# A change to a kernel

A Trainium2 kernel in Tile for eight cores. Each change is traced through the code before it is run; then its result is given, and at the end why.

## The inputs

From the reference program:

~~~python
kernel_name = 'mk_decoder_preln_d1_seqx_r4_095a4c'
~~~

The reference program's inputs, by name, type and shape, before any split over the cores:

~~~text
x: bfloat16 [4, 1024, 256]
ctx_1024: bfloat16 [4, 77, 256]
L0_attn_qkv_w: bfloat16 [768, 256]
L0_attn_qkv_b: bfloat16 [768]
L0_attn_out_w: bfloat16 [256, 256]
L0_attn_out_b: bfloat16 [256]
L0_xattn_Wq: bfloat16 [256, 256]
L0_xattn_bq: bfloat16 [256]
L0_xattn_Wk: bfloat16 [256, 256]
L0_xattn_bk: bfloat16 [256]
L0_xattn_Wv: bfloat16 [256, 256]
L0_xattn_bv: bfloat16 [256]
L0_xattn_Wo: bfloat16 [256, 256]
L0_xattn_bo: bfloat16 [256]
L0_ffn_W_router: bfloat16 [256, 8]
L0_ffn_b_router: bfloat16 [8]
L0_ffn_W1: bfloat16 [8, 256, 1024]
L0_ffn_b1: bfloat16 [8, 1024]
L0_ffn_W2: bfloat16 [8, 1024, 256]
L0_ffn_b2: bfloat16 [8, 256]
~~~

## The kernel

This version passes the check below. Parts that the changes do not touch are left out, as marked.

~~~python
import ml_dtypes
import numpy as np
import concourse.bass as bass
from concourse import mybir
from concourse.kernels.custom_comms.mesh import tile_mesh_allgather_device
from contextlib import ExitStack
BF = mybir.dt.bfloat16
F32 = mybir.dt.float32
AF = mybir.ActivationFunctionType
OP = mybir.AluOpType
AX = mybir.AxisListType
D, H, DH = 256, 16, 16
S, SQ, CTX = 1024, 512, 77
NE, FF = 8, 1024
I32 = mybir.dt.int32
ET = mybir.EngineType
PSUM = bass.MemoryType.PSUM
CHUNKS = ((0, 256), (256, 256))
def input_shard_spec():
    return {
        "x": (("core_a", "core_b"), None, None),
        "ctx_1024": (("core_a", "core_b"), None, None),
    }
# ... lines 24 to 48 left out
    dist = np.abs(il[:, None] - il[None, :]).astype(np.float32)
# ... lines 50 to 53 left out
def kernel(tc, ins, outs):
    nc = tc.nc
    ins = {k: v[:] for k, v in ins.items()}
# ... lines 57 to 65 left out
    def nosync(a, b):
        tc.add_manual_dep(a.ins, b.ins.name, mybir.DependencyInfo(mybir.DependencyClass.NoSync, mybir.DependencyReason.DATA), reason="order")
    def sync(a, b):
        tc.add_manual_dep(a.ins, b.ins.name, mybir.DependencyInfo(mybir.DependencyClass.Sync, mybir.DependencyReason.DATA), reason="order")
    with ExitStack() as es:
        cst = es.enter_context(tc.tile_pool(name="cst", bufs=1))
        wk = es.enter_context(tc.tile_pool(name="wk", bufs=2))
        pp = es.enter_context(tc.tile_pool(name="pp", bufs=6))
        pa = es.enter_context(ExitStack())
        ps2 = pa.enter_context(tc.tile_pool(name="ps2", bufs=3, space=PSUM))
        ps1 = pa.enter_context(tc.tile_pool(name="ps1", bufs=1, space=PSUM))
        late = {}
        class Te:
            chain = False
            last = None
            def _do(self, f, a, k):
                i = f(*a, **k)
                if self.chain and self.last is not None:
                    nosync(i, self.last)
                self.last = i if self.chain else None
                self.tail = i
                return i
            def matmul(self, *a, **k):
                return self._do(nc.tensor.matmul, a, k)
            def transpose(self, *a, **k):
                return self._do(nc.tensor.transpose, a, k)
        te = Te()
        class Dv:
            chain = False
            last = None
            def __getattr__(self, name):
                f = getattr(nc.vector, name)
                def g(*a, **k):
                    i = f(*a, **k)
                    if self.chain and self.last is not None:
                        nosync(i, self.last)
                    self.last = i if self.chain else None
                    return i
                return g
        dv = Dv()
        def C(shape, dt, name, tag=None):
            return cst.tile(shape, dt, name=name, tag=tag or name)
        def big(shape, dt, name):
            return ps2.tile(shape, dt, name=name, tag="sp")
        def pt(shape, dt, name):
            return ps1.tile(shape, dt, name=name, tag="ps1")
        def ac(shape, dt, name):
            return ps1.tile(shape, dt, name=name, tag="acc")
        def bv(shape, dt, name):
            return late["v"].tile(shape, dt, name=name, tag="bv")
        def bs(shape, dt, name):
            return late["v"].tile(shape, dt, name=name, tag="bs")
        def bm(shape, dt, name):
            return late["m"].tile(shape, dt, name=name, tag="bm")
        def by(shape, dt, name):
            return late["m"].tile(shape, dt, name=name, tag="by")
        flip = [0]
        def mix(shape, dt, name):
            flip[0] ^= 1
            return (pt if flip[0] else ac)(shape, dt, name)
        def order(insts):
            for a, b in zip(insts, insts[1:]):
                nosync(b, a)
            return insts[-1]
        c_tri = nc.inline_tensor(bf(np.triu(np.ones((128, 128)), 1)), name="c_tri")
        c_io = nc.inline_tensor(bf(np.tile(np.arange(1, 129), (128, 1))), name="c_io")
# ... lines 132 to 153 left out
        disti = C([128, 128], I32, "disti")
        dist = C([128, 128], F32, "dist")
        last_pool = order([
            nc.gpsimd.iota(disti[:], [[1, 128]], base=0, channel_multiplier=-1),
# ... lines 158 to 161 left out
        di = dv.scalar_tensor_tensor(dist[:], disti[:], -1.0, disti[:], OP.mult, OP.max)
        wqT = C([128, 2, H, 32], BF, "wqT")
        wkT = C([128, 2, H, 32], BF, "wkT")
        wvT = C([128, 2, H, DH], BF, "wvT")
        vaug = C([128, 8, H, 32], BF, "vaug", "share_b")
        nc.gpsimd.memset(wqT[:, :, :, 16:32], 0.0)
        nc.gpsimd.memset(wkT[:, :, :, 16:32], 0.0)
        nc.gpsimd.memset(vaug[:, :, :, 16:32], 1.0)
        mhalf = C([128, 4], F32, "mhalf")
        dv.memset(mhalf[:], -0.5)
        def rsqrt(mv, n, tag):
            y = wk.tile([128, n], F32, name=tag + "y", tag="rs_y")
            dv.tensor_scalar(y[:], mv[:, :, 1], 1e-5, None, OP.add)
            nc.gpsimd.tensor_tensor(y[:], y[:], mhalf[:, 0:n], OP.pow)
            return y
        def layernorm_steps(src, n, name, ps, norm, evac, dstT, after=None, first=None, xn=None, gap=0):
            st = wk.tile([128, n, 6], F32, name=name + "_st", tag="ln_st")
            mv = wk.tile([128, n, 2], F32, name=name + "_mv", tag="ln_mv")
            for i in range(n):
                a = dv.bn_stats(st[:, i, :], src(i))
                if after is not None:
                    nosync(a, after)
            for i in range(n):
                dv.bn_aggr(mv[:, i, :], st[:, i, :])
            rs = rsqrt(mv, n, name)
            if "s" in norm:
                nb = wk.tile([128, n], F32, name=name + "_nb", tag="ln_nb")
                dv.scalar_tensor_tensor(nb[:], mv[:, :, 0], -1.0, rs[:], OP.mult, OP.mult)
            if xn is None:
                xn = wk.tile([128, n, D], BF, name=name + "_xn", tag="ln_xn")
            last = None
            for _ in range(gap):
                yield last
            for i in range(n):
                if norm[i] == "v":
                    last = dv.tensor_scalar(xn[:, i, :], src(i), mv[:, i, 0:1], rs[:, i : i + 1], OP.subtract, OP.mult)
                else:
                    nc.scalar.activation(xn[:, i, :], src(i), AF.Identity, bias=nb[:, i : i + 1], scale=rs[:, i : i + 1])
            for _ in range(gap):
                yield last
            for j, e in enumerate(evac):
                p = ps([128, 2, 256], BF, name + "_T")
                for k in range(2):
                    i = 2 * j + k
                    for c in range(2):
                        t = te.transpose(p[:, c, 128 * k : 128 * k + 128], xn[:, i, 128 * c : 128 * c + 128], ident[:])
                        if first is not None:
                            nosync(t, first)
                (dv.tensor_copy if e == "v" else nc.scalar.copy)(dstT[:, :, 256 * j : 256 * j + 256], p[:])
                yield last
        def layernorm(*a, **k):
            for last in layernorm_steps(*a, **k):
                pass
            return last
        warm = C([128, 512], BF, "warm")
        dv.memset(warm[:], 1.0)
        def warm_up(n, after=None):
            wps = ac([128, 512], F32, "wps")
            for _ in range(n):
                m = te.matmul(wps[:], warm[:, 0:128], warm[:], start=True, stop=True)
                if after is not None:
                    nosync(m, after)
        warm_up(6)
        ex = C([128, H, 128], BF, "ex")
        def ex_heads(t):
            for h in range(4 * t, 4 * t + 4):
                nc.scalar.activation(ex[:, h, :], dist[:], AF.Exp, scale=-(0.5**h))
        ex_heads(0)
        for c in range(2):
            p = big([128, 6 * 128], BF, "wT")
            for i in range(6):
                te.transpose(p[:, 128 * i : 128 * i + 128], wqkv[:, i, 128 * c : 128 * c + 128], ident[:])
            pv = p[:].rearrange("p (h w e) -> p h w e", h=H, w=3)
            nc.scalar.copy(wqT[:, c, :, 0:16], pv[:, :, 0, :])
            nc.scalar.copy(wkT[:, c, :, 0:16], pv[:, :, 1, :])
            nc.scalar.copy(wvT[:, c], pv[:, :, 2, :])
        qcol = C([128, 4], F32, "qcol")
        vcolb = C([128, 4], BF, "vcolb")
        p = pt([128, 32], BF, "rqT")
        rqt = te.transpose(p[:], rq[0:32, :], ident[0:32, 0:32])
        nc.scalar.copy(qcol[:], p[:, 0:4])
        nc.scalar.copy(vcolb[:], p[:, 4:8])
        qT = C([128, 4, SQ], BF, "qT", "share_c")
        kT = C([128, 4, 2, 512], BF, "kT", "share_a")
        xnT = C([128, 2, S], BF, "xnT", "share_d")
        def prep_q(t, lo=0, n=512, ps=None):
            p = (ps or pt)([128, n], F32, "qp")
            for c in range(2):
                te.matmul(p[:], wqT[:, c, 4 * t : 4 * t + 4, :].rearrange("p h e -> p (h e)"), xnT[:, c, lo : lo + n], start=c == 0, stop=c == 1)
            dv.scalar_tensor_tensor(qT[:, t, lo : lo + n], p[:], qcol[:, t : t + 1], qtab[:, lo : lo + n], OP.add, OP.add)
        def prep_k(t, hf, lo=0, n=512, ps=None):
            p = (ps or pt)([128, n], F32, "kp")
            for c in range(2):
                te.matmul(p[:], wkT[:, c, 4 * t : 4 * t + 4, :].rearrange("p h e -> p (h e)"), xnT[:, c, 512 * hf + lo : 512 * hf + lo + n], start=c == 0, stop=c == 1)
            dv.scalar_tensor_tensor(kT[:, t, hf, lo : lo + n], ktab[:, hf, lo : lo + n], slope[:, t : t + 1], p[:], OP.mult, OP.add)
        def prep_v(kb, ps=None, cp=None):
            p = (ps or pt)([128, 2, 256], F32, "vp")
            for i in range(2):
                for c in range(2):
                    te.matmul(p[:, i, :], xnT[:, c, 128 * (kb + i) : 128 * (kb + i) + 128], wvT[:, c].rearrange("p h e -> p (h e)"), start=c == 0, stop=c == 1)
            (cp or dv.tensor_copy)(vaug[:, kb : kb + 2, :, 0:16], p[:].rearrange("p i (h e) -> p i h e", h=H))
        rows = C([128, 128], BF, "rows")
# ... lines 264 to 271 left out
        wrt = C([128, 2, NE], BF, "wrt")
        b2t = C([NE, D], BF, "b2t")
        tri = C([128, 128], BF, "tri")
        iota1 = C([128, 128], BF, "iota1")
# ... lines 276 to 280 left out
        zero1 = C([1, 128], BF, "zero1")
# ... lines 282 to 328 left out
        bvc = lambda c: colsb[:, 68 + c : 69 + c]
        def late_weights(pt, cp):
            wop = C([128, 2, 4, 4, 32], BF, "wop")
            nc.gpsimd.memset(wop[:], 0.0)
# ... lines 333 to 397 left out
            for c in range(2):
                te.matmul(p[:], bvc(c), xWoT[:, c, :], start=c == 0, stop=c == 1)
            dv.tensor_tensor(c2[:], p[:], bo1[:], OP.add)
            yield
            p = pt([CTX, D], F32, "vop")
            for c in range(2):
                te.matmul(p[:], ctxT[:, c, :], nT[:, c, :], start=c == 0, stop=False)
            te.matmul(p[:], ones1[:, 0:CTX], c2[:], start=False, stop=True)
            cp(vo[:], p[:])
            yield
        warm_up(7, rqt)
        ln_a = layernorm(lambda i: xt[:, i, :], 4, "ln1a", mix, "vvvv", "vs", xnT[:, :, 0:512], after=di, first=rqt)
        prep_q(0, 0, 256, pt)
        prep_k(0, 0, 0, 256, ac)
        def ln_other():
            return layernorm_steps(lambda i: xt[:, 4 + i, :], 4, "ln1b", pt, "vvvv", "vv", xnT[:, :, 512:1024], after=ln_a)
        attT = C([128, 4, SQ], BF, "attT")
        N = 32
        batches = [(0, t, 2 * hf + b) for hf in range(2) for t in range(2) for b in range(2)]
        batches += [(ch, t, b) for ch in range(2) for t in range(4) for b in range(4) if ch or t > 1]
        live = {}
        accs = {}
        oraws = {}
        def scores(n):
            ch, t, b = batches[n]
            q0 = 256 * ch
            sps = [big([128, 2, 2, 256], F32, "sp") for _ in range(2)]
            for kk in range(2):
                kb = 2 * b + kk
                for j in range(4):
                    r = 32 * j
                    te.matmul(sps[j // 2][:, j % 2, kk, :], kT[r : r + 32, t, kb // 4, 128 * (kb % 4) : 128 * (kb % 4) + 128], qT[r : r + 32, t, q0 : q0 + 256], start=True, stop=True, skip_group_check=True)
            live[n] = sps
        def exps(n):
            ch, t, b = batches[n]
            out = []
            for pr, sp in enumerate(live[n]):
                pe = pp.tile([128, 2, 2, 256], BF, name="pe")
                a = nc.scalar.activation(pe[:], sp[:], AF.Exp, scale=0.25)
                out.append(pe)
            live[n] = out
            return a
        def diagonal(n):
            ch, t, b = batches[n]
            for pr, pe in enumerate(live[n]):
                for kk in range(2):
                    o = 128 * (2 * b + kk) - 256 * ch
                    if 0 <= o < 256:
                        h0 = 4 * t + 2 * pr
                        (nc.gpsimd, dv)[pr].tensor_tensor(pe[:, :, kk, o : o + 128], pe[:, :, kk, o : o + 128], ex[:, h0 : h0 + 2, :], OP.mult)
        def pv(n):
            ch, t, b = batches[n]
            pair = ch == 0 and t < 2
            if b == 0 and (ch, t) != (0, 1):
                accs[0] = ps1.tile([128, 2, 256], F32, name="acc", tag="acc")
                if pair:
                    te.matmul(accs[0][:].rearrange("p i q -> p (i q)"), zero1[:], warm[0:1, :], start=True, stop=False, skip_group_check=True)
            acc = accs[0]
            reg = t if pair else 0
            pes = live.pop(n)
            for kk in range(2):
                kb = 2 * b + kk
                for j in range(4):
                    te.matmul(acc[32 * j : 32 * j + 32, reg, :], vaug[:, kb, 4 * t + j, :], pes[j // 2][:, j % 2, kk, :], start=kb == 0 and not pair, stop=kb == 7, skip_group_check=True)
            if b == 3:
                oraw = wk.tile([128, 256], BF, name="oraw")
                dv.tensor_copy(oraw[:], acc[:, reg, :])
                oraws[4 * ch + t] = oraw
        def dummy(n):
            for _ in range(n):
                te.matmul(accs[0][:, 1, :], warm[:, 0:128], warm[:, 0:256], start=False, stop=False, skip_group_check=True)
        def norm_a(g):
            p = pt([128, 8], F32, "lp")
            for i in range(2):
                te.matmul(p[:, 4 * i : 4 * i + 4], oraws[g][:, 128 * i : 128 * i + 128], selb[:], start=True, stop=True)
            rl = wk.tile([128, 8], F32, name="rl")
            dv.tensor_scalar(rl[:], p[:], 1e-30, 0.0, OP.subtract, OP.max)
            dv.reciprocal(rl[:], rl[:])
            rlb = wk.tile([128, 2, 4, 32], BF, name="rlb")
            dv.tensor_copy(rlb[:], rl[:].rearrange("p (n j) -> p n j", n=2).unsqueeze(3).to_broadcast([128, 2, 4, 32]))
            oraws[g] = (oraws[g], rlb)
        def norm_b(g):
            oraw, rlb = oraws.pop(g)
            p = pt([128, 256], F32, "rb")
            for i in range(2):
                te.matmul(p[:, 128 * i : 128 * i + 128], rlb[:, i].rearrange("p j e -> p (j e)"), ident[:], start=True, stop=True)
            ch, t = divmod(g, 4)
            dv.tensor_tensor(attT[:, t, 256 * ch : 256 * ch + 256], oraw[:], p[:], OP.mult)
        def attention(first, main, dum):
            te.chain = True
            scores(0)
            for n in range(N + 2):
                dv.chain = n >= 8
                if n < N:
                    a = exps(n)
                    if n == 0:
                        late_loads(a)
                if n >= 10 and n % 4 == 2:
                    norm_a(n // 4 - 1)
                if n >= 11 and n % 4 == 3 and n != 19:
                    norm_b(n // 4 - 1)
                if n == 8:
                    norm_a(0)
                if n == 9:
                    norm_b(0)
                for f in first.get(n, ()):
                    f()
                if n >= 2:
                    pv(n - 2)
                for f in main.get(n, ()):
                    f()
                if n + 1 < N:
                    dummy(dum(n))
                    scores(n + 1)
                if n < N:
                    diagonal(n)
            te.chain = dv.chain = False
            te.end = te.tail
            norm_a(7)
            norm_b(7)
        res = C([128, 4, D], F32, "res")
        class Chunk:
            pass
        def middle(k, ps, norm, gap):
            q = Chunk()
            chunks[k] = q
            t0 = 2 * k
            p = ps([128, 2, D], F32, "op")
            for i in range(2):
                tsl = slice(256 * k + 128 * i, 256 * k + 128 * i + 128)
                for t in range(4):
                    te.matmul(p[:, i, :], attT[:, t, tsl], woT[:, t].rearrange("p c o -> p (c o)"), start=t == 0, stop=False)
                te.matmul(p[:, i, :], ones1[:], outr[:], start=False, stop=True)
                dv.tensor_tensor(res[:, t0 + i, :], p[:, i, :], xt[:, t0 + i, :], OP.add)
                if gap and i == 0:
                    yield
            xn2T = C([128, 2, 256], BF, "xn2T%d" % k)
            yield from layernorm_steps(lambda i: res[:, t0 + i, :], 2, "ln2", ps, norm, "v", xn2T[:], gap=gap)
            p = ps([128, 2, CTX], F32, "xs")
            for i in range(2):
                tsl = slice(128 * i, 128 * i + 128)
                for c in range(2):
                    te.matmul(p[:, i, :], xn2T[:, c, tsl], gT[:, c, :], start=c == 0, stop=False)
                te.matmul(p[:, i, :], ones1[:, 0:128], kbr[:], start=False, stop=True)
            nm = wk.tile([128, 2], F32, name="nm")
            dv.tensor_reduce(nm[:], p[:], AX.X, OP.max)
            dv.tensor_scalar(nm[:], nm[:], -1.0 / 16, None, OP.mult)
            px = wk.tile([128, 2, CTX], BF, name="px")
            ls = wk.tile([128, 2], F32, name="ls")
            for i in range(2):
                nc.scalar.activation(px[:, i, :], p[:, i, :], AF.Exp, bias=nm[:, i : i + 1], scale=1.0 / 16, accum_out=ls[:, i : i + 1])
            for _ in range(gap):
                yield
            dv.reciprocal(ls[:], ls[:])
            for i in range(2):
                dv.tensor_scalar(px[:, i, :], px[:, i, :], ls[:, i : i + 1], None, OP.mult)
            for _ in range(gap):
                yield
            p = ps([CTX, 2, 128], BF, "pxT")
            for i in range(2):
                te.transpose(p[:, i, :], px[:, i, :], ident[:])
            pxT = wk.tile([CTX, 2, 128], BF, name="pxTs")
            dv.tensor_copy(pxT[:], p[:])
            yield
            p = ps([128, 2, D], F32, "xo")
            for i in range(2):
                for c in range(2):
                    te.matmul(p[:, i, :], xn2T[:, c, 128 * i : 128 * i + 128], xWoT[:, c, :], start=c == 0, stop=False)
                te.matmul(p[:, i, :], pxT[:, i, :], vo[:], start=False, stop=True)
                dv.tensor_tensor(res[:, t0 + i, :], p[:, i, :], res[:, t0 + i, :], OP.add)
                if gap and i == 0:
                    yield
            xn3 = C([128, 2, D], BF, "xn3%d" % k)
            xn3T = C([128, 2, 256], BF, "xn3T%d" % k)
            yield from layernorm_steps(lambda i: res[:, t0 + i, :], 2, "ln3", ps, norm, "v", xn3T[:], xn=xn3, gap=gap)
            q.xn3 = xn3
            p = ps([128, 2, NE], F32, "lg")
            for i in range(2):
                for c in range(2):
                    te.matmul(p[:, i, :], xn3T[:, c, 128 * i : 128 * i + 128], wrt[:, c, :], start=c == 0, stop=c == 1)
            lg = wk.tile([128, 2, NE], F32, name="lgs")
            dv.tensor_tensor(lg[:], p[:], brb[:].unsqueeze(1).to_broadcast([128, 2, NE]), OP.add)
            m8 = wk.tile([128, 2, 8], F32, name="m8")
            sel = wk.tile([128, 2, NE], BF, name="sel")
            for i in range(2):
                dv.max(m8[:, i, :], lg[:, i, :])
            dv.tensor_tensor(sel[:], lg[:], m8[:, :, 1:2].to_broadcast([128, 2, NE]), OP.is_ge)
            for _ in range(gap):
                yield
            p = ps([128, 2, 2, NE], F32, "pos")
            te.matmul(p[:, 0].rearrange("p i e -> p (i e)"), tri[:], sel[:].rearrange("p i e -> p (i e)"), start=True, stop=True)
            te.matmul(p[0:1, 1].rearrange("p i e -> p (i e)"), onesc[:], sel[:].rearrange("p i e -> p (i e)"), start=True, stop=True)
            s1 = C([128, 2, NE], F32, "s1%d" % k)
            dv.scalar_tensor_tensor(s1[:], p[:, 0], 1.0, sel[:], OP.add, OP.mult)
            cf = wk.tile([1, 2, NE], F32, name="cf")
            q.cnt = C([1, NE], I32, "cnt%d" % k)
            dv.tensor_copy(cf[:], p[0:1, 1])
            dv.tensor_tensor(cf[:, 0], cf[:, 0], cf[:, 1], OP.max)
            dv.tensor_scalar(q.cnt[:], cf[:, 0], 1.0, 128.0, OP.max, OP.min)
            q.d = C([128, 2, NE, 128], BF, "d%d" % k, ("d0", "share_d")[k])
            nm = wk.tile([128, 2], F32, name="nm2")
            ee = wk.tile([128, 2, NE], F32, name="ee")
            s2 = wk.tile([128, 2], F32, name="s2")
            wm = wk.tile([128, 2, NE], F32, name="wm")
            wmb = wk.tile([128, 2, NE], BF, name="wmb")
            dv.tensor_scalar(nm[:], m8[:, :, 0], -1.0, None, OP.mult)
            for i in range(2):
                nc.scalar.activation(ee[:, i, :], lg[:, i, :], AF.Exp, bias=nm[:, i : i + 1])
            for _ in range(gap):
                yield
            for h in range(4):
                for e in range(2 * h, 2 * h + 2):
                    for i in range(2):
                        dv.tensor_scalar(q.d[:, i, e, :], iota1[:], s1[:, i, e : e + 1], None, OP.is_equal)
                yield
            for i in range(2):
                dv.scalar_tensor_tensor(wm[:, i, :], lg[:, i, :], m8[:, i, 1:2], ee[:, i, :], OP.is_ge, OP.mult, accum_out=s2[:, i : i + 1])
            dv.reciprocal(s2[:], s2[:])
            for i in range(2):
                dv.tensor_scalar(wm[:, i, :], wm[:, i, :], s2[:, i : i + 1], None, OP.mult)
            dv.tensor_copy(wmb[:], wm[:])
# ... lines 619 to 621 left out
            for i in range(2):
                te.transpose(p[:, i, :], wmb[:, i, :], ident[:])
            q.wmT = C([NE, 2, 128], BF, "wmT%d" % k)
            dv.tensor_copy(q.wmT[:], p[:])
            yield
            p = ps([128, NE, 2], F32, "wsl")
            for e in range(NE):
                for i in range(2):
                    te.matmul(p[:, e, i : i + 1], q.d[:, i, e, :], wmb[:, i, e : e + 1], start=True, stop=True, skip_group_check=True)
            q.ws = C([128, NE, 2], F32, "ws%d" % k)
            dv.tensor_copy(q.ws[:], p[:])
            yield
            q.p = C([128, NE, 2, 128], BF, "p%d" % k, ("p0", "share_c")[k])
            for h in range(4):
                p = ps([128, 2, 2, 128], BF, "pT")
                for e in range(2):
                    for i in range(2):
                        te.transpose(p[:, e, i, :], q.d[:, i, 2 * h + e, :], ident[:])
                (nc.scalar.copy if norm != "vv" and h % 2 else dv.tensor_copy)(q.p[:, 2 * h : 2 * h + 2], p[:])
                yield
        def shapes(q, k):
            ld, ns = nc.values_load_multi_w_load_instructions(q.cnt[:], engines=[ET.PE, ET.DVE, ET.Activation], min_val=1, max_val=128, skip_runtime_bounds_check_because="clamped to 1..128 when computed")
            if k == 0:
                for i in ld:
                    nosync(i, te.end)
            q.reg = {}
            for eng, pat in ((nc.tensor, [(128, 1)]), (nc.vector, [(128, 4)]), (nc.scalar, [(128, 4)])):
                one, two, four, wide = (eng.to_reg(v) for v in (1, 2, 4, 128))
                pat = [(wide, four)]
                for e in range(0, NE, 2):
                    rs, sh = [], []
                    for d in range(2):
                        a = eng.shape_register(16 * k + 2 * (e + d))
                        b = eng.shape_register(16 * k + 2 * (e + d) + 1)
                        rs += [a, b]
                        sh += [[(one, ns[e + d]), (wide, two)], [(one, ns[e + d])] + ([] if eng is nc.tensor else pat)]
                        q.reg[eng, e + d] = [a, b]
                    m = eng.move_shape(rs, sh)
                    for d in range(2):
                        q.reg[eng, e + d].append(m)
        def mmx(q, e, which, out, lhsT, rhs, start, stop):
            r = q.reg[nc.tensor, e]
            i = te.matmul(out.shape_from_register(r[which]), lhsT, rhs.shape_from_register(r[which]), start=start, stop=stop, skip_group_check=True)
            nosync(i, r[2])
        def evx(q, e, which, eng, out, src, bias=None):
            r = q.reg[eng, e]
            o, s = out.shape_from_register(r[which]), src.shape_from_register(r[which])
            if bias is None:
                i = eng.tensor_copy(o, s) if eng is nc.vector else eng.activation(o, s, AF.Copy)
            elif eng is nc.vector:
                i = eng.tensor_scalar(o, s, bias, 0.0, OP.add, OP.max)
            else:
                i = eng.activation(o, s, AF.Relu, bias=bias)
            nosync(i, r[2])
        def experts(k):
            q = chunks[k]
            shapes(q, k)
            xgs = {}
            xn3 = q.xn3
            yacc = by([128, 2, D], F32, "ya")
            te.matmul(yacc[:].rearrange("p i d -> p (i d)"), zero1[:], warm[0:1, :], start=True, stop=False, skip_group_check=True)
            for i in range(2):
                te.matmul(yacc[:, i, :], q.wmT[:, i, :], b2t[:], start=False, stop=False, skip_group_check=True)
            hTs, yps = {}, {}
            def gath(e):
                p = (bv, bs)[e % 2]([128, 2, 2, 128], F32, "gp")
                for c in range(2):
                    for i in range(2):
                        mmx(q, e, 1, p[:, c, i, :], xn3[:, i, 128 * c : 128 * c + 128], q.d[:, i, e, :], True, True)
                xgs[e] = wk.tile([128, 2, 2, 128], BF, name="xg", bufs=4)
                evx(q, e, 1, (nc.vector, nc.scalar)[e % 2], xgs[e][:].rearrange("p c i s -> p (c i) s"), p[:].rearrange("p c i s -> p (c i) s"))
            def up(e, h):
                if h == 0:
                    hTs[e] = [wk.tile([128, 4, 2, 128], BF, name="hT" + n, bufs=2) for n in "vs"]
                for w, ps in enumerate((bv, bs)):
                    p = ps([128, 2, 2, 128], F32, "hp")
                    for f in range(2):
                        for c in range(2):
                            fo = 128 * (4 * h + 2 * w + f)
                            mmx(q, e, 0, p[:, f], w1[:, e, c, fo : fo + 128], xgs[e][:, c], c == 0, c == 1)
                    for f in range(2):
                        evx(q, e, 0, (nc.vector, nc.scalar)[w], hTs[e][w][:, 2 * h + f], p[:, f], b1c(e, 4 * h + 2 * w + f))
            def down(e):
                p = bv([128, 2, 2, 128], F32, "yp")
                hT = hTs.pop(e)
                for d in range(2):
                    for f in range(8):
                        mmx(q, e, 0, p[:, d], w2[:, e, f, 128 * d : 128 * d + 128], hT[f // 2 % 2][:, 2 * (f // 4) + f % 2], f == 0, f == 7)
                evx(q, e, 1, nc.vector, yTs[e % 2][:].rearrange("p d i s -> p (d i) s"), p[:].rearrange("p d i s -> p (d i) s"))
            def turn(e):
                yps[e] = []
                for i in range(2):
                    p = (bv, bs)[i]([128, D], BF, "yt")
                    for d in range(2):
                        te.transpose(p[:, 128 * d : 128 * d + 128], yTs[e % 2][:, d, i, :], ident[:])
                    y = wk.tile([128, D], BF, name="ys%d" % i, bufs=3)
                    yps[e].append(y)
                    if i == 0:
                        dv.tensor_scalar(y[:], p[:], q.ws[:, e, 0:1], None, OP.mult)
                    else:
                        nc.scalar.activation(y[:], p[:], AF.Copy, scale=q.ws[:, e, 1:2])
            def back(e):
                y = yps.pop(e)
                for i in range(2):
                    te.matmul(yacc[:, i, :], q.p[:, e, i, :], y[i][:], start=False, stop=e == NE - 1, skip_group_check=True)
            gath(0)
            gath(1)
            yield
            for s in range(NE + 3):
# ... lines 731 to 737 left out
                if 1 <= s <= NE:
                    down(s - 1)
                    yield
                if 2 <= s <= NE + 1:
                    turn(s - 2)
                    yield
                if 3 <= s:
                    back(s - 3)
            q.mine = C([128, 2, D], BF, "mine%d" % k)
            dv.tensor_tensor(q.mine[:], yacc[:], res[:, 2 * k : 2 * k + 2, :], OP.add)
        def gather(k):
            q = chunks[k]
            every = C([128, 8, 2 * D], BF, "every%d" % k, ("share_a", "share_b")[k])
            tile_mesh_allgather_device(tc, every[:], q.mine[:].rearrange("p i d -> p (i d)"), "R p f -> S p R f", replica_groups=[list(range(8))])
            o = out.rearrange("(r t p) d -> p r t d", r=8, p=128)
            for r in range(8):
                eng = (nc.sync, nc.scalar)[r % 2 * k]
                eng.dma_start(o[:, r, 2 * k : 2 * k + 2, :], every[:, r, :].rearrange("p (t d) -> p t d", t=2))
        chunks = {}
        def pull(g, n):
            for _ in range(n):
                if next(g, "end") == "end":
                    return False
            return True
        lw = late_weights(pt, dv.tensor_copy)
        ga = middle(0, pt, "vv", 1)
        lno = ln_other()
        first, main = {}, {}
        def at(n, where, f, *a):
            where.setdefault(n, []).append(lambda: f(*a))
        at(0, first, prep_k, 0, 0, 256, 256, pt)
        at(0, main, prep_q, 1, 0, 256, ac)
        at(1, first, prep_k, 1, 0)
        at(1, main, prep_v, 0, ac)
        at(1, main, pull, lno, 1)
        at(1, main, ex_heads, 1)
        at(2, first, prep_v, 2)
        at(2, main, pull, lno, 1)
        at(3, main, prep_k, 0, 1)
        at(4, first, prep_v, 4)
# ... lines 778 to 787 left out
        for n, t in ((13, 0), (17, 1), (20, 2), (25, 3)):
            at(n, first if n in (13, 17) else main, prep_q, t, 256, 256)
        for n, where in ((11, main), (12, first), (12, main), (13, main), (14, first), (14, main), (15, first), (15, main), (16, first), (16, main), (17, main), (18, main)):
            at(n, where, pull, lw, 1)
        at(19, first, norm_b, 3)
        for n, where in ((19, main), (20, first), (21, first), (21, main), (22, main), (23, main), (24, first), (24, main), (25, first), (26, first), (26, main), (27, main), (28, first), (28, main), (29, first), (29, main), (30, first), (30, main), (31, main)):
            at(n, where, pull, ga, 1)
        attention(first, main, lambda n: 0 if n < 10 else 1 if n in (19, 20, 24, 25) else 4)
        pull(ga, 999)
        pa.close()
        late["v"] = es.enter_context(tc.tile_pool(name="psv", bufs=3, space=PSUM, reuse_waits="tile"))
        late["m"] = es.enter_context(tc.tile_pool(name="psm", bufs=1, space=PSUM, reuse_waits="tile"))
        gb = middle(1, bm, "vs", 0)
        pull(gb, 999)
        pull(experts(0), 999)
        gather(0)
        pull(experts(1), 999)
        gather(1)
~~~

## The check

Each version is built for the chip and then run in the instruction-level simulator with its race detector on. The run must end, and the outputs must be finite and agree with the reference within bounds. A version can fail by a data race, a semaphore race, a deadlock, NaN or inf, wrong values, a read of memory that it has not written, or a refusal by the build. The simulator fills memory that was never written with NaN and refuses most reads of bytes that still belong to an earlier tile. Tile gives a tile its slot at its first write; tiles of one tag take their slots in the order in which the code first writes them, while other ready work may be reordered; a deadlock over slots is found when the kernel is built.

## Change 1, to the kernel above

~~~diff
--- before.py
+++ after.py
@@ -90,11 +90,13 @@
             def transpose(self, *a, **k):
                 return self._do(nc.tensor.transpose, a, k)
         te = Te()
-        class Dv:
+        class Ordered:
             chain = False
             last = None
+            def __init__(self, eng):
+                self.eng = eng
             def __getattr__(self, name):
-                f = getattr(nc.vector, name)
+                f = getattr(self.eng, name)
                 def g(*a, **k):
                     i = f(*a, **k)
                     if self.chain and self.last is not None:
@@ -102,7 +104,7 @@
                     self.last = i if self.chain else None
                     return i
                 return g
-        dv = Dv()
+        dv, sc = Ordered(nc.vector), Ordered(nc.scalar)
         def C(shape, dt, name, tag=None):
             return cst.tile(shape, dt, name=name, tag=tag or name)
         def big(shape, dt, name):
@@ -119,6 +121,8 @@
             return late["m"].tile(shape, dt, name=name, tag="bm")
         def by(shape, dt, name):
             return late["m"].tile(shape, dt, name=name, tag="by")
+        def cur(shape, dt, name):
+            return (by if late else pt)(shape, dt, name)
         flip = [0]
         def mix(shape, dt, name):
             flip[0] ^= 1
@@ -196,7 +200,7 @@
                 if norm[i] == "v":
                     last = dv.tensor_scalar(xn[:, i, :], src(i), mv[:, i, 0:1], rs[:, i : i + 1], OP.subtract, OP.mult)
                 else:
-                    nc.scalar.activation(xn[:, i, :], src(i), AF.Identity, bias=nb[:, i : i + 1], scale=rs[:, i : i + 1])
+                    sc.activation(xn[:, i, :], src(i), AF.Identity, bias=nb[:, i : i + 1], scale=rs[:, i : i + 1])
             for _ in range(gap):
                 yield last
             for j, e in enumerate(evac):
@@ -207,7 +211,7 @@
                         t = te.transpose(p[:, c, 128 * k : 128 * k + 128], xn[:, i, 128 * c : 128 * c + 128], ident[:])
                         if first is not None:
                             nosync(t, first)
-                (dv.tensor_copy if e == "v" else nc.scalar.copy)(dstT[:, :, 256 * j : 256 * j + 256], p[:])
+                (dv.tensor_copy if e == "v" else sc.copy)(dstT[:, :, 256 * j : 256 * j + 256], p[:])
                 yield last
         def layernorm(*a, **k):
             for last in layernorm_steps(*a, **k):
@@ -225,22 +229,22 @@
         ex = C([128, H, 128], BF, "ex")
         def ex_heads(t):
             for h in range(4 * t, 4 * t + 4):
-                nc.scalar.activation(ex[:, h, :], dist[:], AF.Exp, scale=-(0.5**h))
+                sc.activation(ex[:, h, :], dist[:], AF.Exp, scale=-(0.5**h))
         ex_heads(0)
         for c in range(2):
             p = big([128, 6 * 128], BF, "wT")
             for i in range(6):
                 te.transpose(p[:, 128 * i : 128 * i + 128], wqkv[:, i, 128 * c : 128 * c + 128], ident[:])
             pv = p[:].rearrange("p (h w e) -> p h w e", h=H, w=3)
-            nc.scalar.copy(wqT[:, c, :, 0:16], pv[:, :, 0, :])
-            nc.scalar.copy(wkT[:, c, :, 0:16], pv[:, :, 1, :])
-            nc.scalar.copy(wvT[:, c], pv[:, :, 2, :])
+            sc.copy(wqT[:, c, :, 0:16], pv[:, :, 0, :])
+            sc.copy(wkT[:, c, :, 0:16], pv[:, :, 1, :])
+            sc.copy(wvT[:, c], pv[:, :, 2, :])
         qcol = C([128, 4], F32, "qcol")
         vcolb = C([128, 4], BF, "vcolb")
         p = pt([128, 32], BF, "rqT")
         rqt = te.transpose(p[:], rq[0:32, :], ident[0:32, 0:32])
-        nc.scalar.copy(qcol[:], p[:, 0:4])
-        nc.scalar.copy(vcolb[:], p[:, 4:8])
+        sc.copy(qcol[:], p[:, 0:4])
+        sc.copy(vcolb[:], p[:, 4:8])
         qT = C([128, 4, SQ], BF, "qT", "share_c")
         kT = C([128, 4, 2, 512], BF, "kT", "share_a")
         xnT = C([128, 2, S], BF, "xnT", "share_d")
@@ -433,7 +437,7 @@
             out = []
             for pr, sp in enumerate(live[n]):
                 pe = pp.tile([128, 2, 2, 256], BF, name="pe")
-                a = nc.scalar.activation(pe[:], sp[:], AF.Exp, scale=0.25)
+                a = sc.activation(pe[:], sp[:], AF.Exp, scale=0.25)
                 out.append(pe)
             live[n] = out
             return a
@@ -478,7 +482,7 @@
             oraws[g] = (oraws[g], rlb)
         def norm_b(g):
             oraw, rlb = oraws.pop(g)
-            p = pt([128, 256], F32, "rb")
+            p = cur([128, 256], F32, "rb")
             for i in range(2):
                 te.matmul(p[:, 128 * i : 128 * i + 128], rlb[:, i].rearrange("p j e -> p (j e)"), ident[:], start=True, stop=True)
             ch, t = divmod(g, 4)
@@ -511,13 +515,11 @@
                     scores(n + 1)
                 if n < N:
                     diagonal(n)
-            te.chain = dv.chain = False
+            norm_a(7)
             te.end = te.tail
-            norm_a(7)
-            norm_b(7)
         res = C([128, 4, D], F32, "res")
         class Chunk:
-            pass
+            ready = False
         def middle(k, ps, norm, gap):
             q = Chunk()
             chunks[k] = q
@@ -545,7 +547,7 @@
             px = wk.tile([128, 2, CTX], BF, name="px")
             ls = wk.tile([128, 2], F32, name="ls")
             for i in range(2):
-                nc.scalar.activation(px[:, i, :], p[:, i, :], AF.Exp, bias=nm[:, i : i + 1], scale=1.0 / 16, accum_out=ls[:, i : i + 1])
+                sc.activation(px[:, i, :], p[:, i, :], AF.Exp, bias=nm[:, i : i + 1], scale=1.0 / 16, accum_out=ls[:, i : i + 1])
             for _ in range(gap):
                 yield
             dv.reciprocal(ls[:], ls[:])
@@ -602,13 +604,15 @@
             wmb = wk.tile([128, 2, NE], BF, name="wmb")
             dv.tensor_scalar(nm[:], m8[:, :, 0], -1.0, None, OP.mult)
             for i in range(2):
-                nc.scalar.activation(ee[:, i, :], lg[:, i, :], AF.Exp, bias=nm[:, i : i + 1])
+                sc.activation(ee[:, i, :], lg[:, i, :], AF.Exp, bias=nm[:, i : i + 1])
             for _ in range(gap):
                 yield
             for h in range(4):
                 for e in range(2 * h, 2 * h + 2):
                     for i in range(2):
                         dv.tensor_scalar(q.d[:, i, e, :], iota1[:], s1[:, i, e : e + 1], None, OP.is_equal)
+                if h == 3:
+                    q.ready = True
                 yield
             for i in range(2):
                 dv.scalar_tensor_tensor(wm[:, i, :], lg[:, i, :], m8[:, i, 1:2], ee[:, i, :], OP.is_ge, OP.mult, accum_out=s2[:, i : i + 1])
@@ -637,7 +641,7 @@
                 for e in range(2):
                     for i in range(2):
                         te.transpose(p[:, e, i, :], q.d[:, i, 2 * h + e, :], ident[:])
-                (nc.scalar.copy if norm != "vv" and h % 2 else dv.tensor_copy)(q.p[:, 2 * h : 2 * h + 2], p[:])
+                (sc.copy if late and h % 2 else dv.tensor_copy)(q.p[:, 2 * h : 2 * h + 2], p[:])
                 yield
         def shapes(q, k):
             ld, ns = nc.values_load_multi_w_load_instructions(q.cnt[:], engines=[ET.PE, ET.DVE, ET.Activation], min_val=1, max_val=128, skip_runtime_bounds_check_because="clamped to 1..128 when computed")
@@ -665,23 +669,27 @@
             nosync(i, r[2])
         def evx(q, e, which, eng, out, src, bias=None):
             r = q.reg[eng, e]
+            eo = dv if eng is nc.vector else sc
             o, s = out.shape_from_register(r[which]), src.shape_from_register(r[which])
             if bias is None:
-                i = eng.tensor_copy(o, s) if eng is nc.vector else eng.activation(o, s, AF.Copy)
+                i = eo.tensor_copy(o, s) if eng is nc.vector else eo.activation(o, s, AF.Copy)
             elif eng is nc.vector:
-                i = eng.tensor_scalar(o, s, bias, 0.0, OP.add, OP.max)
+                i = eo.tensor_scalar(o, s, bias, 0.0, OP.add, OP.max)
             else:
-                i = eng.activation(o, s, AF.Relu, bias=bias)
+                i = eo.activation(o, s, AF.Relu, bias=bias)
             nosync(i, r[2])
         def experts(k):
             q = chunks[k]
             shapes(q, k)
             xgs = {}
             xn3 = q.xn3
-            yacc = by([128, 2, D], F32, "ya")
-            te.matmul(yacc[:].rearrange("p i d -> p (i d)"), zero1[:], warm[0:1, :], start=True, stop=False, skip_group_check=True)
-            for i in range(2):
-                te.matmul(yacc[:, i, :], q.wmT[:, i, :], b2t[:], start=False, stop=False, skip_group_check=True)
+            yacc = None
+            def begin():
+                yacc = by([128, 2, D], F32, "ya")
+                te.matmul(yacc[:].rearrange("p i d -> p (i d)"), zero1[:], warm[0:1, :], start=True, stop=False, skip_group_check=True)
+                for i in range(2):
+                    te.matmul(yacc[:, i, :], q.wmT[:, i, :], b2t[:], start=False, stop=False, skip_group_check=True)
+                return yacc
             hTs, yps = {}, {}
             def gath(e):
                 p = (bv, bs)[e % 2]([128, 2, 2, 128], F32, "gp")
@@ -719,7 +727,7 @@
                     if i == 0:
                         dv.tensor_scalar(y[:], p[:], q.ws[:, e, 0:1], None, OP.mult)
                     else:
-                        nc.scalar.activation(y[:], p[:], AF.Copy, scale=q.ws[:, e, 1:2])
+                        sc.activation(y[:], p[:], AF.Copy, scale=q.ws[:, e, 1:2])
             def back(e):
                 y = yps.pop(e)
                 for i in range(2):
@@ -741,6 +749,8 @@
                 if 2 <= s <= NE + 1:
                     turn(s - 2)
                     yield
+                if s == 3:
+                    yacc = begin()
                 if 3 <= s:
                     back(s - 3)
             q.mine = C([128, 2, D], BF, "mine%d" % k)
@@ -760,7 +770,7 @@
                     return False
             return True
         lw = late_weights(pt, dv.tensor_copy)
-        ga = middle(0, pt, "vv", 1)
+        ga = middle(0, cur, "vv", 1)
         lno = ln_other()
         first, main = {}, {}
         def at(n, where, f, *a):
@@ -793,13 +803,34 @@
         for n, where in ((19, main), (20, first), (21, first), (21, main), (22, main), (23, main), (24, first), (24, main), (25, first), (26, first), (26, main), (27, main), (28, first), (28, main), (29, first), (29, main), (30, first), (30, main), (31, main)):
             at(n, where, pull, ga, 1)
         attention(first, main, lambda n: 0 if n < 10 else 1 if n in (19, 20, 24, 25) else 4)
-        pull(ga, 999)
         pa.close()
         late["v"] = es.enter_context(tc.tile_pool(name="psv", bufs=3, space=PSUM, reuse_waits="tile"))
         late["m"] = es.enter_context(tc.tile_pool(name="psm", bufs=1, space=PSUM, reuse_waits="tile"))
-        gb = middle(1, bm, "vs", 0)
-        pull(gb, 999)
-        pull(experts(0), 999)
+        sc.chain = True
+        e0 = experts(0)
+        pull(e0, 1)
+        norm_b(7)
+        pull(e0, 1)
+        pull(ga, 1)
+        pull(e0, 1)
+        gb = middle(1, bm, "vv", 1)
+        going = True
+        while going:
+            going = pull(gb, 1)
+            pull(e0, 1)
+            if chunks[1].ready:
+                break
+            pull(ga, 1)
+        e1 = experts(1)
+        pull(e1, 1)
+        more = [True, True]
+        while more[0]:
+            more = [pull(e0, 1), pull(gb, 1)]
+            pull(e1, 1)
+        te.chain = dv.chain = sc.chain = False
         gather(0)
-        pull(experts(1), 999)
+        te.chain = dv.chain = sc.chain = True
+        while pull(e1, 1):
+            pass
+        te.chain = dv.chain = sc.chain = False
         gather(1)
~~~

### Trace

1. The diff, hunk by hunk.
 - `Dv` becomes `Ordered(eng)`, with instances `dv` and `sc`.
 - `cur` picks tag `by` once `late` is filled, otherwise `ps1`.
 - LayerNorm, `ex_heads`, weight copies, `exps`, `px`, `ee`, the `pT` evacuation, `evx` and `turn` move from `nc.scalar` to `sc`, or to `dv`/`sc`.
 - `norm_b` takes its `rb` tile through `cur`.
 - `attention` keeps the chains on, drops `norm_b(7)` and sets `te.end` after `norm_a(7)`.
 - `Chunk.ready` is set after the last `q.d` write.
 - `yacc` is allocated in `begin()` at `s == 3`.
 - `ga` uses `cur`, and `gb` becomes `"vv"` with gap 1.
 - The tail interleaves `e0`, `ga`, `gb` and `e1`. They share PSUM tags `bv`, `bs`, `bm`, `by` and the `wk` tags `xg`, `hTv`, `hTs`, `ys0`, `ys1`.

2. Ordered wrapper. `self.eng` is set in `__init__`, so `__getattr__` is not reached for it. `sc.activation` returns the instruction, so `late_loads(a)` and `nosync(i, r[2])` still receive one. Both operate on the same engines as before. This closes.

3. Is `late` filled when `cur` picks `by`? `late["v"]` and `late["m"]` are assigned after `pa.close()`, and `norm_b(7)` is called after that. During attention `late` is empty, so `ps1` is taken. PSUM afterwards is 3 `bv` + 3 `bs` + `bm` + `by` = 8 banks, which is all there are. This closes.

4. Pull numbering for `experts`. Lines 731 to 737 are left out; they must hold the `up(s, 0)` and `up(s, 1)` calls, since `up` is not called elsewhere, and later gathers, since only `gath(0)` and `gath(1)` are printed. Taking one yield after each `up`: pull 1 is gath 0 and 1; 2, 3 are up(0); 4, 5 up(1); 6 down(0); 7, 8 up(2); 9 down(1); 10 turn(0); 11 to 14 are up(3), down(2), turn(1). Pull 15 runs `begin()`, back(0) and up(4,0). Then 19, 20 are up(5), 21 down(4), 22 turn(3), 23, 24 up(6), 25 down(5), 26 turn(4), and pull 34 ends the generator.

5. Is `by`, with one slot, held by two tiles at once? The visible yields of `middle` with gap 1 are 1 after `op`, 3 in ln2, 3 to `pxT`, 1 in `xo`, 3 in ln3, 1 after `sel`, 1 after `ee`, then 4 for `q.d`, so `ready` comes at pull 17. Attention pulls `ga` 19 times, leaving a handful (lines 619 to 621 may add one). They finish within about six later `ga` pulls, well before `e0` pull 15. `yacc` of chunk 0 then holds `by` until `q.mine`. `e0` has had 3 + 17 = 20 pulls when `e1` starts, so it ends at pull 34, in iteration 14. The `e1` pull after that is its 15th, which is exactly `begin()`. The one slot is handed over in code order; this closes, and it supports the numbering.

6. Are `q.wmT`, `q.ws` and `q.p` written before use? For chunk 0, `ws` comes at the latest early in the first loop, before turn(0) at pull 10, and `begin` comes at 15. For chunk 1, `gb` resumes at pull 18 beside `e1` pull 2, and needs some seven pulls against turn(0) at 10 and `begin` at 15; `ws` is ready by iteration 3. This closes. `yacc` is assigned in `experts` and read by `back` as a closure variable, so that name is sound.

7. `bm` tiles held over `op` and `xo` yields belong to `gb` alone. `bv` and `bs` tiles start and end inside one step. By themselves these tags do not over-commit.

8. Does `hT` fit with two generators alive? The allocation is `wk.tile([128, 4, 2, 128], BF, name="hT" + n, bufs=2)`. The pool and names do not depend on `k`, so both generators share two slots per tag. An `hT` is first written by the `evx` in `up(e, 0)` and last read by the matmuls in `down(e)`. Since `down(s - 1)` follows `up(s)`, one generator alone already holds two.

9. Run the second loop.
 - Before it: after `e0` pull 20, hT(e0,4) and hT(e0,5) are live, two of two.
 - Iteration 1: `e0` 21 is down(4), which frees one; `e1` 2 is up(0,0), which takes it. Live: (e0,5), (e1,0).
 - Iteration 2: turn(3), then `e1` up(0,1). Still two.
 - Iteration 3: `e0` 23 is up(6,0), which needs a third tile.
 A slot returns only at `e0` down(5), pull 25, or at `e1` down(0), pull 6; both belong to iteration 5.

10. Could the scheduler run down(5) ahead? `te.chain` is True here, and `_do` adds an edge from each PE instruction to the one before. The PE can run up(6,0), whose matmuls do not touch `hT`. Their evacuations on `dv` and `sc` wait for the `hT` slot, and both of those chains are on, so every later evacuation waits behind them. Then `e1` up(1,0) takes a second `bv` and `bs`, and `e0` up(6,1) a third. A gather, or `e1` up(1,1), then needs a fourth of three, and cannot be given one because nothing evacuates. down(5) lies behind it in the PE chain. The cycle is: `hT` slot, down(5), an earlier PE write needing a `bv`/`bs` slot, an evacuation, and the `hT` slot again.

11. Does this depend on the hidden yields? A different phase moves the iteration, but `e1` holds at least one `hT` in steady state while `e0` needs two at each remaining `up`. `ys` has the same shape: turn(e+1) precedes back(e), so two per generator against `bufs=3`.

12. `yTs[e % 2]` is also shared, its definition left out. `e0` down(4) writes `yTs[0]` at iteration 1 and turn(4) reads it at iteration 6, while `e1` down(0) writes `yTs[0]` at iteration 5. If it is one pair for both chunks, chunk 0 would get wrong values, but only in a kernel that gets built.

13. Weighing. The `hT` over-commitment holds on every schedule, because all three engines are chained in code order, and a slot deadlock is met at build. The `yTs` overwrite comes later, in values. The forecast is a deadlock over slots.

Verdict before the run: it deadlocks (chance of passing: 4 in 100).

### Result

The version deadlocked.

~~~text
concourse.bass_interp.DeadlockException: Deadlock detected!
Tile hTs_2358 (needed by I-2371, InstActivation from kernel.py::101) is waiting for a slot of tag 'hTs' (without tag= or offset=, a tile's tag is its name) of pool 'wk' (bufs=2); all of that tag's slots are held by hTs_2146, hTs_2304.
Tile hTv_2357 (needed by I-2364, InstTensorScalarPtr from kernel.py::101) is waiting for a slot of tag 'hTv' (without tag= or offset=, a tile's tag is its name) of pool 'wk' (bufs=2); all of that tag's slots are held by hTv_2145, hTv_2303.
Tile pT_2423 (needed by I-2424, InstMatmult from kernel.py::82) is waiting for a slot of tag 'bm' of pool 'psm' (bufs=1); all of that tag's slots are held by wsl_2373.
If the tiles on a line above must be live at the same time, raise bufs= for their tag or give some of them another tag.
Core 0, ins I-2365, InstTensorScalarPtr from kernel.py::101 deadlocked waiting for instruction I-2364, InstTensorScalarPtr from kernel.py::101 to start in instruction I-2365
Core 0, ins I-2372, InstActivation from kernel.py::101 deadlocked waiting for instruction I-2371, InstActivation from kernel.py::101 to start in instruction I-2372
Core 0, ins I-2407, InstActivation from concourse/kernels
~~~

## Trying a fix

Steps 8 to 10 found it. The message's 'hTs_2358' and 'hTv_2357' each wait with both slots of bufs=2 held. The blocked chains also stop 'pT_2423' behind 'wsl_2373'. The excerpt is cut at its last line. Step 12's 'yTs' overwrite needs mending too, and the 'xg' and 'ys' counts are raised with it.

~~~diff
--- before.py
+++ after.py
@@ -692,4 +692,9 @@
                 return yacc
             hTs, yps = {}, {}
+            yT = yTs
+            if k == 1:
+                yT = [C([128, 2, 2, 128], BF, "yTnext%d" % d) for d in range(2)]
+                for y in yT:
+                    nc.gpsimd.memset(y[:], 0.0)
             def gath(e):
                 p = (bv, bs)[e % 2]([128, 2, 2, 128], F32, "gp")
@@ -697,9 +702,9 @@
                     for i in range(2):
                         mmx(q, e, 1, p[:, c, i, :], xn3[:, i, 128 * c : 128 * c + 128], q.d[:, i, e, :], True, True)
-                xgs[e] = wk.tile([128, 2, 2, 128], BF, name="xg", bufs=4)
+                xgs[e] = wk.tile([128, 2, 2, 128], BF, name="xg", bufs=6)
                 evx(q, e, 1, (nc.vector, nc.scalar)[e % 2], xgs[e][:].rearrange("p c i s -> p (c i) s"), p[:].rearrange("p c i s -> p (c i) s"))
             def up(e, h):
                 if h == 0:
-                    hTs[e] = [wk.tile([128, 4, 2, 128], BF, name="hT" + n, bufs=2) for n in "vs"]
+                    hTs[e] = [wk.tile([128, 4, 2, 128], BF, name="hT" + n, bufs=4) for n in "vs"]
                 for w, ps in enumerate((bv, bs)):
                     p = ps([128, 2, 2, 128], F32, "hp")
@@ -716,5 +721,5 @@
                     for f in range(8):
                         mmx(q, e, 0, p[:, d], w2[:, e, f, 128 * d : 128 * d + 128], hT[f // 2 % 2][:, 2 * (f // 4) + f % 2], f == 0, f == 7)
-                evx(q, e, 1, nc.vector, yTs[e % 2][:].rearrange("p d i s -> p (d i) s"), p[:].rearrange("p d i s -> p (d i) s"))
+                evx(q, e, 1, nc.vector, yT[e % 2][:].rearrange("p d i s -> p (d i) s"), p[:].rearrange("p d i s -> p (d i) s"))
             def turn(e):
                 yps[e] = []
@@ -722,6 +727,6 @@
                     p = (bv, bs)[i]([128, D], BF, "yt")
                     for d in range(2):
-                        te.transpose(p[:, 128 * d : 128 * d + 128], yTs[e % 2][:, d, i, :], ident[:])
-                    y = wk.tile([128, D], BF, name="ys%d" % i, bufs=3)
+                        te.transpose(p[:, 128 * d : 128 * d + 128], yT[e % 2][:, d, i, :], ident[:])
+                    y = wk.tile([128, D], BF, name="ys%d" % i, bufs=4)
                     yps[e].append(y)
                     if i == 0:
~~~

Each generator holds at most two hT tiles per tag, so four slots serve both in code order. Four ys slots match two generators with two each, and six xg slots allow three each. Chunk 1 gets its own zeroed yT pair, so columns beyond the count stay finite. The extra SBUF is 13 KiB per partition, which the left-out tiles could make too much. The single by slot, registers for both chunks and hidden yields remain risks, but the counts favour passing. Chance of passing: 77 in 100.

The patched version passed the check.

The run bears out that four `hT` slots per tag, together with the other hunks, close the deadlock; the patched version was not run on a chip. It cures the fault and gives up SBUF, but no overlap. "Steps 8 to 10 found it" is too wide: step 10's last link names the wrong slot. The `xg`, `ys` and `yT` hunks were not tested alone; three `xg` tiles each and a shared `yTs` pair are guesses at left-out lines.

## Why change 1 failed

The deciding rule is that a slot returns only after its tile's last reader. Here the readers of the two tiles held per tag, in `e0` `down(5)` and `e1` `down(0)`, are both chained on the PE behind work that waits for the blocked `dv` chain. The PE stops in the `gb` pull before `e1` `up(1, 1)`, at the transposes into `pT`: the one `bm` slot is still held by the tile whose copy waits on `dv`. Up to there `bv` and `bs` need three slots each and have three.

Before the change `pull(experts(0), 999)` ended before `experts(1)` began, so a pair of `hT` slots per tag served one generator, and `down(s - 1)` freed a slot before the next `up(s + 1, 0)` asked for it.

On a chip. The build stops while the instructions are being ordered, so no program exists and nothing reaches a chip.

The trace in hindsight. The forecast before the run was right. Step 9 decided it: a third `hT` at `e0` `up(6, 0)`.

Step 10 is false on the closing link, "A gather, or `e1` up(1,1), then needs a fourth of three". The message lists no `bv` or `bs` wait; the slot that stops the PE is the `bm` one.

Steps 4, 9 and 12 rest on left-out lines. The result supports step 4's numbering. Step 11's `ys` excess recounts to four tiles at `e0` pull 33 and `e1` pull 14, which the four slots of the patched version hold. With three, `back(6)` could still free one, since nothing on the PE before it needs that slot, so this would likely be a wait, not a deadlock. Step 12's `yTs` overwrite was never run: the failing version was not built, and the patched version gives chunk 1 its own pair.

To carry over. When two generators that share pool tags are interleaved under full engine chains, count the live tiles of every tag at each joint step against `bufs`, the single-slot PSUM tags included. Check that the step that frees a slot is not chained behind the one waiting for it.
